# Grouped attention with a routed expert feed-forward and gated residual

A Trainium2 kernel in raw Bass, and a series of changes to it. Each change is traced through the code, then its result is given.

The kernel normalises 64 token tiles, routes each token to one of eight experts and scatters the normalised rows into `xs_dram` by slot. Attention then runs in four block groups on the tensor, vector, scalar and Pool engines. In the two middle groups, with a start at the end of the first group, 72 expert tiles run through `ffn_transpose`, `ffn_up` and `ffn_down`, with `evac_xsT`, `relu` and `evac_y` on the scalar engine and loads and stores on the sync queue. The halves of `xs`, `w1slot`, `hT` and `ysb` alternate by tile, and hand-counted semaphores that are never reset order the handovers. At the end Pool gathers the expert rows from `y_dram`, and a closing loop forms the gated sum and stores it from the two halves of `fin_r`.

## The inputs

The reference program's inputs, by name, type and shape:

~~~text
L0_attn_x: float32 [32, 256, 128]
L0_attn_w_qkvw: float32 [128, 512]
L0_attn_w_out: float32 [128, 128]
L0_ffn_centroids: float32 [8, 128]
L0_ffn_gamma: float32 [8, 128]
L0_ffn_beta: float32 [8, 128]
L0_ffn_W1: float32 [8, 512, 128]
L0_ffn_b1: float32 [8, 512]
L0_ffn_W2: float32 [8, 128, 512]
L0_ffn_b2: float32 [8, 128]
~~~

## The kernel

This version passes the check below.

~~~python
from contextlib import ExitStack
import concourse.bass as bass
from concourse import mybir
F32 = mybir.dt.float32
BF16 = mybir.dt.bfloat16
I32 = mybir.dt.int32
U32 = mybir.dt.uint32
ALU = mybir.AluOpType
ACT = mybir.ActivationFunctionType
AX_X = mybir.AxisListType.X
P = 128
D = 128
B, S = 32, 256
NT = B * S // P
H = 16
NI = 4
NR = 4
C = D // NI
NP = C // 2
SCALE = 2.0 ** -0.5
EPS = 1e-5
E = 8
F = 512
FC = F // P
FT = 72
FTL = FT + 4
W1C = F + FC
GT = 8
NG = NT // GT
NBG = 4
BGT = NT // NBG
HP = NP // 2
N = HP * H
SZ = H * N
NQ = 2 * NI
FFN_BGS = (1, 2)
PER_BG = FT // len(FFN_BGS)
FFN_STEPS = [5, 4] * 4
ZERO_DMAS = -(-FTL * D // SZ)
class Count:
    def __init__(self, sem):
        self.sem, self.n, self.base = sem, 0, 0
    def inc(self, ins):
        ins.then_inc(self.sem, 1)
        self.n += 1
    def wait(self, eng):
        eng.wait_ge(self.sem, self.base + self.n)
    def step(self, eng, ins):
        self.inc(ins)
        self.wait(eng)
    def turn(self, it, per):
        self.start, self.per, self.base = self.n, per, it * per
    def left(self, turns):
        assert self.n - self.start == self.per, (self.n - self.start, self.per)
        self.n, self.base = self.start + turns * self.per, 0
def work_uses(bg, last):
    uses = []
    for q in range(NQ):
        m = q // 2
        if q % 2 == 0 and (m < NI - 1 or not last):
            uses += [(q, "vw", bg * NI + m + 1, j) for j in range(2)]
        if q == 4 and not last:
            uses += [(q, "xT", bg + 1, j) for j in range(4)]
        if q % 2 == 1 and (m < 2 or not last):
            uses += [(q, "qk", bg * NI + m + 2, j) for j in range(2)]
        if q == NQ - 1:
            uses += [(NQ, "oT", bg, j) for j in range(4)]
    return uses
def program(nc, x, w_qkvw, w_out, centroids, gamma, beta, W1, b1, W2, b2, out):
    with ExitStack() as ctx:
        def sb(name, shape, dt=F32):
            return ctx.enter_context(nc.sbuf_tensor(name, shape, dt))
        def sem(name):
            return ctx.enter_context(nc.semaphore(name))
        xs_dram = nc.dram_tensor("xs_dram", [FTL * P, D], F32, kind="Internal").ap()
        y_dram = nc.dram_tensor("y_dram", [FT * P, D], F32, kind="Internal").ap()
        xf = x.rearrange("b s d -> (b s) d")
        outf = out.rearrange("b s d -> (b s) d")
        A = sb("A", [P, SZ])
        Bb = sb("Bb", [P, SZ])
        EXY = sb("EXY", [P, 2, 3, SZ])
        QK = sb("QK", [P, 2, 2, 2, NP, H])
        VW = sb("VW", [P, 2, 2, 2, NP, H])
        x_bg = sb("x_bg", [P, BGT, D])
        xnT = sb("xnT", [P, BGT * P])
        OO = sb("OO", [P, 2 * H * D])
        O = OO[:, 0:H * D].rearrange("p (h c) -> p h c", h=H)
        OT = OO[:, H * D:]
        xhat = sb("xhat", [P, NT * D])
        s_all = xhat
        WW = sb("WW", [P, E * W1C + E * F])
        W1s = WW[:, 0:E * W1C]
        W2s = WW[:, E * W1C:]
        f_all = WW[:, 0:NT * D]
        w1slot = sb("w1slot", [P, 2, W1C])
        xs = sb("xs", [P, 2, D])
        xsT = sb("xsT", [P, 2, P])
        hT = sb("hT", [P, 2, FC, P])
        ysb = sb("ysb", [P, 2, D])
        wq = sb("wq", [P, NI * NR * C])
        wo = sb("wo", [P, NI, D])
        ident = sb("ident", [P, P])
        perm = sb("perm", [P, P])
        tri = sb("tri", [P, P], BF16)
        onesb = sb("onesb", [P, P], BF16)
        ones = sb("ones", [1, P])
        eps = sb("eps", [P, 1])
        b2row = sb("b2row", [1, E * D])
        small = sb("small", [3 * E + E * FC, D])
        smallT = sb("smallT", [P, 3 * E + E * FC])
        cT, gT, bT = (smallT[:, E * n:E * n + E] for n in range(3))
        b1T = smallT[:, 3 * E:]
        RS = sb("RS", [P, NT])
        NM = sb("NM", [P, NT])
        alpha = sb("alpha", [P, NT])
        slot = sb("slot", [P, NT], U32)
        ids = sb("ids", [P, FTL], I32)
        st = sb("st", [P, GT, 6])
        mv = sb("mv", [P, GT, 2])
        dev = sb("dev", [P, GT])
        rs = sb("rs", [P, GT])
        nm = sb("nm", [P, GT])
        rden = sb("rden", [P, N])
        idle = sb("idle", [P, 1])
        osb = sb("osb", [P, 2, N])
        rt = sb("rt", [P, 8, NT])
        r8 = sb("r8", [P, 8, E])
        tot_i = sb("tot_i", [P, E], I32)
        tile_no = sb("tile_no", [P, FTL])
        ids_f = sb("ids_f", [P, FTL])
        flat = EXY[:, :, :, :].rearrange("p a b n -> p (a b n)")
        w1raw = flat[:, 0:E * F].rearrange("p (m d) -> p m d", d=D)
        w2raw = flat[:, E * F:2 * E * F].rearrange("p (e f) -> p e f", f=F)
        x_st = flat[:, 8192:10240].rearrange("p (s k d) -> p s k d", s=2, k=GT)
        xn_st = flat[:, 10240:12288].rearrange("p (s k d) -> p s k d", s=2, k=GT)
        xnT_g = A[:, 0:GT * P]
        zeros = Bb
        scores = OO[:, 0:512].rearrange("p (t e) -> p t e", e=E)
        eq = OO[:, 512:1024].rearrange("p (t e) -> p t e", e=E)
        oh = OO[:, 1024:1536].rearrange("p (t e) -> p t e", e=E)
        cum = [OO[:, 1536 + 512 * n:2048 + 512 * n].rearrange("p (t e) -> p t e", e=E) for n in range(2)]
        ohb = sb("ohb", [P, NT * E], BF16)
        bank = [ctx.enter_context(nc.psum_tensor(f"bank{n}", [P, 512], F32)) for n in range(8)]
        work = bank[0:2]
        sums = bank[2:4]
        hT_ps, xsT_ps, y_ps, out_ps = bank[4:8]
        small_in, w_in, wraw_in = sem("small_in"), sem("w_in"), sem("wraw_in")
        x_in = [sem("x_in0"), sem("x_in1")]
        zeroed, scattered, gathered = sem("zeroed"), sem("scattered"), sem("gathered")
        consts, dve_own = sem("consts"), sem("dve_own")
        pool_own = sem("pool_own")
        smallT_ps, smallT_ready = sem("smallT_ps"), sem("smallT_ready")
        var1, dev1 = sem("var_ready"), sem("dev_ready")
        xn_ready, xnT_ps, xnT_sb = sem("xn_ready"), sem("xnT_ps"), sem("xnT_sb")
        sc_ps, sc_ready = sem("sc_ps"), sem("sc_ready")
        oh_ready, prefix_ps, mx_ready, emx_ready = sem("oh_ready"), sem("prefix_ps"), sem("mx_ready"), sem("emx_ready")
        route_ready, xhat_ready = sem("route_ready"), sem("xhat_ready")
        wT_ps, wT_ready, b1_ps, w1_ready = sem("wT_ps"), sem("wT_ready"), sem("b1_ps"), sem("w1_ready")
        xbg_in, xnb_ready = sem("xbg_in"), sem("xnb_ready")
        filled = {k: sem(k + "_ps") for k in ("qk", "vw", "xT", "oT")}
        ready = {k: sem(k + "_ready") for k in ("qk", "vw", "xT", "oT")}
        s_ready, exp_ready = sem("s_ready"), sem("exp_ready")
        ev0_ready, ev1_ready = sem("ev0_ready"), sem("ev1_ready")
        sum_ready, f_ready = sem("sum_ready"), sem("f_ready")
        proj_ps, proj_ready = sem("proj_ps"), sem("proj_ready")
        xs_in = [sem("xs_in0"), sem("xs_in1")]
        w1_in = [sem("w1_in0"), sem("w1_in1")]
        y_out = [sem("y_out0"), sem("y_out1")]
        xsT_full, xsT_ready = sem("xsT_full"), sem("xsT_ready")
        h_full, h_ready = sem("h_full"), sem("h_ready")
        y_full, y_ready = sem("y_full"), sem("y_ready")
        fx_in = [sem("fx_in0"), sem("fx_in1")]
        fxn_ready, z_ready, g_ready, res_ready = sem("fxn_ready"), sem("z_ready"), sem("g_ready"), sem("res_ready")
        res_out = [sem("res_out0"), sem("res_out1")]
        block = ctx.enter_context(nc.Block())
        def bgs(eng, body):
            body(0, None)
            with eng.Fori(0, len(FFN_BGS)) as turn:
                body(turn + FFN_BGS[0], turn)
            body(NBG - 1, None)
        def ffn_tiles(turn):
            k, steps = 0, []
            for n in FFN_STEPS:
                steps.append([(turn * PER_BG + k + j, turn * (PER_BG // 2), k + j) for j in range(n)])
                k += n
            return steps
        NF = 4 * D
        fin_x = [A[:, n * NF:(n + 1) * NF] for n in range(2)]
        fin_z = [A[:, (2 + n) * NF:(3 + n) * NF] for n in range(2)]
        fin_n = [Bb[:, n * NF:(n + 1) * NF] for n in range(2)]
        fin_r = [Bb[:, (2 + n) * NF:(3 + n) * NF] for n in range(2)]
        def fin_rows(ap, bg, i):
            t0 = i * BGT + bg * 4
            return ap[bass.ds(t0 * P, NF // D * P), :].rearrange("(k p) d -> p k d", p=P)
        @block.sync
        def _(sp):
            def load_x(g, s):
                sp.dma_start(x_st[:, s], xf[bass.ds(g * (GT * P), GT * P), :].rearrange("(k p) d -> p k d", p=P))\
                    .then_inc(x_in[s], 16)
            load_x(0, 0)
            load_x(1, 1)
            sp.dma_start(wq[:, :], w_qkvw).then_inc(w_in, 16)
            for i in range(NI):
                sp.dma_start(wo[C * i:C * i + C, :, :], w_out.rearrange("(j c) n -> c j n", c=C)).then_inc(w_in, 16)
            sp.dma_start(b2row[:, :], b2.rearrange("(a e) d -> a (e d)", a=1)).then_inc(w_in, 16)
            with sp.Fori(0, NG // 2 - 1) as it:
                for s in range(2):
                    sp.wait_ge(xn_ready, it * 2 + s + 1)
                    load_x(it * 2 + s + 2, s)
            def load_bg(bg):
                for k in range(0, BGT, GT):
                    sp.dma_start(x_bg[:, k:k + GT, :], xf[bass.ds(bg * (BGT * P) + k * P, GT * P), :]
                                 .rearrange("(k p) d -> p k d", p=P)).then_inc(xbg_in, 16)
            load_bg(0)
            def load_xs(k, half, j):
                sp.dma_start(xs[:, j % 2, :], xs_dram[bass.ds(k * P, P), :]).then_inc(xs_in[j % 2], 16)
            def load_w1(k, half, j):
                e = sp.value_load(ids[0:1, bass.ds(k, 1)], min_val=0, max_val=E - 1)
                sp.dma_start(w1slot[:, j % 2, :], W1s[:, bass.ds(e * W1C, W1C)]).then_inc(w1_in[j % 2], 16)
            def body(bg, turn):
                if turn is None and bg == NBG - 1:
                    return
                sp.wait_ge(filled["xT"], bg * 4 + 4)
                load_bg(bg + 1)
                if turn is None:
                    sp.wait_ge(route_ready, 2)
                    sp.wait_ge(w1_ready, 1)
                    sp.wait_ge(scattered, 16 * NT)
                    for k in range(2):
                        load_xs(k, 0, k)
                        load_w1(k, 0, k)
                    for k in range(2, 4):
                        sp.wait_ge(xsT_full, k - 1)
                        load_xs(k, 0, k)
                    sp.wait_ge(h_ready, FC)
                    load_w1(2, 0, 2)
                    return
                for steps in ffn_tiles(turn):
                    for k, half, j in steps:
                        sp.wait_ge(xsT_full, k + 3)
                        load_xs(k + 4, half, j + 4)
                        sp.wait_ge(h_ready, (k + 2) * FC)
                        load_w1(k + 3, half, j + 3)
                        sp.wait_ge(y_ready, k + 1)
                        sp.dma_start(y_dram[bass.ds(k * P, P), :], ysb[:, j % 2, :]).then_inc(y_out[j % 2], 16)
            bgs(sp, body)
            def load_fin(bg, i):
                sp.dma_start(fin_x[i % 2].rearrange("p (k d) -> p k d", d=D), fin_rows(xf, bg, i))\
                    .then_inc(fx_in[i % 2], 16)
            def store_fin(bg, i):
                sp.wait_ge(res_ready, bg * NI + i + 1)
                sp.dma_start(fin_rows(outf, bg, i), fin_r[i % 2].rearrange("p (k d) -> p k d", d=D))\
                    .then_inc(res_out[i % 2], 16)
            sp.wait_ge(f_ready, NBG * NQ)
            load_fin(0, 0)
            load_fin(0, 1)
            with sp.Fori(0, NBG - 1) as bg:
                for i in range(NI):
                    store_fin(bg, i)
                    load_fin(bg + (i + 2) // NI, (i + 2) % NI)
            for i in range(NI):
                store_fin(NBG - 1, i)
                if i < 2:
                    load_fin(NBG - 1, i + 2)
            for s in range(2):
                sp.wait_ge(res_out[s], 16 * NBG * NI // 2)
        @block.gpsimd
        def _(pool):
            own = Count(pool_own)
            own.inc(pool.memset(ident[:, :], 0.0))
            own.inc(pool.memset(tri[:, :], 1.0))
            pool.memset(onesb[:, :], 1.0).then_inc(consts, 1)
            pool.memset(ones[:, :], 1.0).then_inc(consts, 1)
            pool.memset(eps[:, :], EPS).then_inc(consts, 1)
            own.wait(pool)
            pool.affine_select(out=ident[:, :], in_=ident[:, :], compare_op=ALU.not_equal, fill=1.0, base=0,
                               pattern=[[-1, P]], channel_multiplier=1).then_inc(consts, 1)
            pool.wait_ge(consts, 4)
            pool.tensor_copy(perm[:, :].rearrange("p (j m) -> p j m", j=4),
                             ident[:, :].rearrange("p (m j) -> p j m", j=4)).then_inc(consts, 1)
            pool.affine_select(out=tri[:, :], in_=tri[:, :], compare_op=ALU.is_gt, fill=0.0, base=0,
                               pattern=[[1, P]], channel_multiplier=-1).then_inc(consts, 1)
            pool.iota(tile_no[:, :], [[1, FTL]], base=0, channel_multiplier=0,
                      allow_small_or_imprecise_dtypes=True).then_inc(consts, 1)
            own.step(pool, pool.memset(zeros[:, :], 0.0))
            flat_xs = xs_dram.rearrange("(p r) d -> p (r d)", p=P)
            per, at = FTL * D, 0
            while at < per:
                n = min(SZ, per - at)
                pool.dma_start(flat_xs[:, at:at + n], zeros[:, 0:n]).then_inc(zeroed, 16)
                at += n
            pool.wait_ge(zeroed, 16 * ZERO_DMAS)
            pool.wait_ge(route_ready, 1)
            pool.wait_ge(xhat_ready, NG)
            for t in range(NT):
                pool.indirect_dma_start(out=xs_dram, out_offset=bass.IndirectOffsetOnAxis(ap=slot[:, t:t + 1], axis=0),
                                        in_=xhat[:, t * D:(t + 1) * D], in_offset=None).then_inc(scattered, 16)
            def ev1(n, q):
                if q % 2 == 0:
                    pool.wait_ge(ready["vw"], n + 2)
                pool.wait_ge(exp_ready, n + 1)
                if not (isinstance(n, int) and n < 2):
                    pool.wait_ge(sum_ready, n - 1)
                m, p0 = (q // 2) % 2, HP * (q % 2)
                pool.tensor_tensor(
                    EXY[:, q % 2, 2, :].rearrange("p (g r h) -> p g r h", g=H, h=H),
                    EXY[:, q % 2, 0, :].rearrange("p (g r h) -> p g r h", g=H, h=H),
                    VW[:, m, 1, 0, p0:p0 + HP, :].rearrange("p r g -> p g r").unsqueeze(3).broadcast_to([P, H, HP, H]),
                    ALU.mult).then_inc(ev1_ready, 1)
            ev1(0, 0)
            def body(bg, turn):
                last = turn is None and bg == NBG - 1
                for q in range(NQ):
                    if not (last and q == NQ - 1):
                        ev1(bg * NQ + q + 1, (q + 1) % NQ)
                    if last:
                        if q == 0:
                            for s in range(2):
                                pool.wait_ge(y_out[s], 16 * (FT // 2))
                            pool.wait_ge(h_full, FT + 1)
                            for s in range(2):
                                pool.wait_ge(w1_in[s], 16 * ((FT + 4) // 2 - s))
                        for t in range(q * NT // NQ, (q + 1) * NT // NQ):
                            pool.indirect_dma_start(out=f_all[:, t * D:(t + 1) * D], out_offset=None, in_=y_dram,
                                                    in_offset=bass.IndirectOffsetOnAxis(ap=slot[:, t:t + 1], axis=0))\
                                .then_inc(gathered, 16)
            bgs(pool, body)
        @block.scalar
        def _(act):
            for n, w in enumerate((centroids, gamma, beta)):
                act.dma_start(small[E * n:E * n + E, :], w).then_inc(small_in, 16)
            act.dma_start(small[3 * E:, :], b1.rearrange("e (c f) -> (e c) f", c=FC)).then_inc(small_in, 16)
            act.dma_start(w1raw, W1.rearrange("e (c p) d -> p (e c) d", p=P)).then_inc(wraw_in, 16)
            act.dma_start(w2raw, W2.rearrange("e n f -> n e f")).then_inc(wraw_in, 16)
            act.wait_ge(smallT_ps, 1)
            act.activation(smallT[:, :], work[0][:, 0:3 * E + E * FC], ACT.Copy).then_inc(smallT_ready, 1)
            def group(g, s, first):
                act.wait_ge(var1, g * 2 + 1)
                act.activation(dev[:, :], mv[:, :, 1], ACT.Sqrt, bias=eps[:, 0:1]).then_inc(dev1, 1)
                for j in range(2):
                    act.wait_ge(xnT_ps, g * 2 + j + 1)
                    if j == 0 and not first:
                        act.wait_ge(sc_ps, g)
                    act.activation(xnT_g[:, 512 * j:512 * j + 512], work[j][:, :], ACT.Copy).then_inc(xnT_sb, 1)
                act.wait_ge(var1, g * 2 + 2)
                act.activation(dev[:, :], mv[:, :, 1], ACT.Sqrt, bias=eps[:, 0:1]).then_inc(dev1, 1)
                act.wait_ge(sc_ps, g + 1)
                act.activation(scores[:, bass.ds(g * GT, GT), :].rearrange("p t e -> p (t e)"), out_ps[:, 0:GT * E],
                               ACT.Copy).then_inc(sc_ready, 1)
            act.wait_ge(consts, 7)
            group(0, 0, True)
            group(1, 1, False)
            with act.Fori(1, NG // 2) as it:
                for s in range(2):
                    group(it * 2 + s, s, False)
            act.wait_ge(mx_ready, 1)
            act.activation(rt[:, 2, :], rt[:, 0, :], ACT.Exp, scale=-1.0).then_inc(emx_ready, 1)
            for u in range(2 * E):
                act.wait_ge(wT_ps, u + 1)
                e = u % E
                dst = W1s[:, e * W1C:e * W1C + F] if u < E else W2s[:, e * F:(e + 1) * F]
                act.activation(dst, work[u % 2][:, :], ACT.Copy).then_inc(wT_ready, 1)
            def normalise(bg):
                act.wait_ge(xbg_in, (bg + 1) * (16 * BGT // GT))
                for k in range(BGT):
                    t = bg * BGT + k
                    ins = act.activation(x_bg[:, k, :], x_bg[:, k, :], ACT.Identity, scale=RS[:, bass.ds(t, 1)],
                                         bias=NM[:, bass.ds(t, 1)])
                ins.then_inc(xnb_ready, 1)
            def evac(kind, n, j, u):
                per = 2 if kind in ("qk", "vw") else 4
                act.wait_ge(filled[kind], n * per + j + 1)
                src = work[u % 2]
                if kind == "xT":
                    if j == 0 and not isinstance(n, int) or isinstance(n, int) and n:
                        act.wait_ge(filled["vw"], n * 2 * NI)
                    tok = xnT[:, :].rearrange("p (h b a) -> p b h a", h=H, a=H)
                    dst = tok[:, 2 * j:2 * j + 2, :, :]
                    src = src[:, :].rearrange("p (b h a) -> p b h a", b=2, h=H)
                elif kind == "oT":
                    if not isinstance(n, int) or n:
                        act.wait_ge(proj_ps, n * NI)
                    dst = OT.rearrange("p (m h a) -> p h m a", h=H, a=4)[:, 4 * j:4 * j + 4, :, :]
                    src = src[:, :].rearrange("p (h m a) -> p h m a", h=4, a=4)
                else:
                    parity = evac.parity
                    if not isinstance(n, int) or n >= 2:
                        act.wait_ge(s_ready if kind == "qk" else f_ready, n * 2 - 2)
                    buf = QK if kind == "qk" else VW
                    hh = H // 2
                    dst = buf[:, parity, :, :, :, hh * j:hh * j + hh].rearrange("p d r c h -> p d (r c) h")
                    src = src[:, :].rearrange("p (h rc d) -> p d rc h", h=hh, d=2)
                act.activation(dst, src, ACT.Copy).then_inc(ready[kind], 1)
            def exp(n, q):
                act.wait_ge(s_ready, n + 1)
                if not (isinstance(n, int) and n < 2):
                    act.wait_ge(sum_ready, n - 1)
                act.activation(EXY[:, q % 2, 0, :], A[:, :], ACT.Exp, scale=SCALE).then_inc(exp_ready, 1)
            def evac_xsT(k, j):
                act.wait_ge(xsT_full, k + 1)
                if not (isinstance(k, int) and k < 2):
                    act.wait_ge(h_full, k - 1)
                act.activation(xsT[:, j % 2, :], xsT_ps[:, 0:P], ACT.Copy).then_inc(xsT_ready, 1)
            def relu(k, j):
                act.wait_ge(h_full, k + 1)
                if not (isinstance(k, int) and k < 2):
                    act.wait_ge(y_full, k - 1)
                for c in range(FC):
                    act.activation(hT[:, j % 2, c, :], hT_ps[:, c * P:(c + 1) * P], ACT.Relu,
                                   bias=w1slot[:, j % 2, F + c:F + c + 1]).then_inc(h_ready, 1)
            def evac_y(k, half, j):
                act.wait_ge(y_full, k + 1)
                act.wait_ge(y_out[j % 2], (half + j // 2) * 16)
                act.activation(ysb[:, j % 2, :], y_ps[:, 0:D], ACT.Copy).then_inc(y_ready, 1)
            normalise(0)
            for j in range(4):
                evac("xT", 0, j, j)
            for n, (kind, c) in enumerate((("qk", 0), ("vw", 0), ("qk", 1))):
                for j in range(2):
                    evac.parity = c % 2
                    evac(kind, c, j, 2 * n + j)
            act.wait_ge(wT_ps, 2 * E)
            exp(0, 0)
            exp(1, 1)
            def body(bg, turn):
                last = turn is None and bg == NBG - 1
                uses = work_uses(bg, last)
                ffn = ffn_tiles(turn) if turn is not None else [[]] * NQ
                for q in range(NQ + 1):
                    for u, (qq, kind, n, j) in enumerate(uses):
                        if qq == q:
                            evac.parity = {0: 1, 1: 0, 2: 0, 3: 1, 4: 1, 5: 0, 6: 0, 7: 1}.get(q)
                            evac(kind, n, j, u)
                    if q == NQ:
                        if turn is None and not last:
                            act.wait_ge(scattered, 16 * NT)
                        for i in range(NI):
                            w = bg * NI + i
                            act.wait_ge(proj_ps, w + 1)
                            act.activation(s_all[:, bass.ds(w * 512, 512)], out_ps[:, :], ACT.Copy)\
                                .then_inc(proj_ready, 1)
                        break
                    for k, half, j in ffn[q]:
                        evac_xsT(k + 2, j + 2)
                        relu(k + 1, j + 1)
                        evac_y(k, half, j)
                    if q == 2 and not last:
                        normalise(bg + 1)
                    if not last or q < NQ - 2:
                        exp(bg * NQ + q + 2, q)
                if turn is None and not last:
                    evac_xsT(0, 0)
                    evac_xsT(1, 1)
                    relu(0, 0)
            bgs(act, body)
            with act.Fori(0, NBG) as bg:
                for i in range(NI):
                    act.wait_ge(fx_in[i % 2], (bg * 2 + i // 2 + 1) * 16)
                    for k in range(4):
                        t = bg * 4 + i * BGT + k
                        ins = act.activation(fin_n[i % 2][:, k * D:(k + 1) * D], fin_x[i % 2][:, k * D:(k + 1) * D],
                                             ACT.Identity, scale=RS[:, bass.ds(t, 1)], bias=NM[:, bass.ds(t, 1)])
                    ins.then_inc(fxn_ready, 1)
                    act.wait_ge(z_ready, bg * NI + i + 1)
                    act.activation(fin_z[i % 2], fin_z[i % 2], ACT.Silu).then_inc(g_ready, 1)
        @block.tensor
        def _(pe):
            pe.wait_ge(consts, 7)
            pe.wait_ge(small_in, 64)
            rows = 3 * E + E * FC
            pe.transpose(work[0][:, 0:rows], small[:, :], ident[0:rows, 0:rows]).then_inc(smallT_ps, 1)
            pe.wait_ge(smallT_ready, 1)
            def group(g, s, first):
                pe.wait_ge(xn_ready, g + 1)
                for j in range(2):
                    if not first:
                        pe.wait_ge(xnT_sb, g * 2 + j - 1)
                    for k in range(4):
                        ins = pe.transpose(work[j][:, k * P:(k + 1) * P], xn_st[:, s, 4 * j + k, :], ident[:, :])
                    ins.then_inc(xnT_ps, 1)
                if not first:
                    pe.wait_ge(sc_ready, g)
                for k in range(GT):
                    if k % 4 == 0:
                        pe.wait_ge(xnT_sb, g * 2 + k // 4 + 1)
                    ins = pe.matmul(out_ps[:, k * E:(k + 1) * E], xnT_g[:, k * P:(k + 1) * P], cT,
                                    start=True, stop=True)
                ins.then_inc(sc_ps, 1)
            group(0, 0, True)
            group(1, 1, False)
            with pe.Fori(1, NG // 2) as it:
                for s in range(2):
                    group(it * 2 + s, s, False)
            pe.wait_ge(oh_ready, 1)
            pe.matmul(sums[0][:, :], tri[:, :], ohb[:, :], start=True, stop=True)
            pe.matmul(sums[1][:, :], onesb[:, :], ohb[:, :], start=True, stop=True).then_inc(prefix_ps, 1)
            pe.wait_ge(wraw_in, 32)
            pe.wait_ge(xnT_sb, 2 * NG)
            for u in range(2 * E):
                if u >= 2:
                    pe.wait_ge(wT_ready, u - 1)
                e = u % E
                for c in range(FC):
                    src = w1raw[:, e * FC + c, :] if u < E else w2raw[:, e, c * P:(c + 1) * P]
                    ins = pe.transpose(work[u % 2][:, c * P:(c + 1) * P], src, ident[:, :])
                ins.then_inc(wT_ps, 1)
            pe.wait_ge(sc_ready, NG)
            for m in range(E * FC):
                e, c = m // FC, m % FC
                ins = pe.matmul(out_ps[:, m:m + 1], W1s[:, e * W1C + c * P:e * W1C + (c + 1) * P], bT[:, e:e + 1],
                                start=True, stop=True)
            ins.then_inc(b1_ps, 1)
            def fill(kind, n, j, u):
                dst = work[u % 2]
                if kind == "xT":
                    if j == 0:
                        pe.wait_ge(xnb_ready, n + 1)
                    for k in range(4):
                        ins = pe.transpose(dst[:, k * P:(k + 1) * P], x_bg[:, 4 * j + k, :], ident[:, :])
                elif kind == "oT":
                    if j == 0:
                        pe.wait_ge(f_ready, n * NQ + NQ)
                    for k in range(4):
                        ins = pe.transpose(dst[:, k * P:(k + 1) * P], O[:, 4 * j + k, :], perm[:, :])
                else:
                    hh, tok = H // 2, xnT[:, :].rearrange("p (h n) -> p h n", h=H)
                    off = fill.i * NR * C + (0 if kind == "qk" else 2 * C)
                    for h in range(hh):
                        ins = pe.matmul(dst[:, h * 2 * C:(h + 1) * 2 * C], tok[:, hh * j + h, :],
                                        wq[:, off:off + 2 * C], start=True, stop=True)
                ins.then_inc(filled[kind], 1)
            def copied(kind, n, j):
                per = 2 if kind in ("qk", "vw") else 4
                pe.wait_ge(ready[kind], n * per + j + 1)
            def sum_keys(n, q):
                pe.wait_ge(ev0_ready, n + 1)
                pe.wait_ge(ev1_ready, n + 1)
                if not (isinstance(n, int) and n < 2):
                    pe.wait_ge(f_ready, n - 1)
                for g in range(H):
                    ins = pe.matmul(sums[q % 2][:, 0:3 * N], ident[:, :], EXY[:, q % 2, :, g * N:(g + 1) * N],
                                    start=(g == 0), stop=(g == H - 1))
                ins.then_inc(sum_ready, 1)
            def ffn_transpose(k, half, j):
                pe.wait_ge(xs_in[j % 2], (half + j // 2 + 1) * 16)
                if not (isinstance(k, int) and k < 1):
                    pe.wait_ge(xsT_ready, k)
                pe.transpose(xsT_ps[:, 0:P], xs[:, j % 2, :], ident[:, :]).then_inc(xsT_full, 1)
            def ffn_up(k, half, j):
                pe.wait_ge(w1_in[j % 2], (half + j // 2 + 1) * 16)
                pe.wait_ge(xsT_ready, k + 1)
                if not (isinstance(k, int) and k < 1):
                    pe.wait_ge(h_ready, k * FC)
                for c in range(FC):
                    ins = pe.matmul(hT_ps[:, c * P:(c + 1) * P], w1slot[:, j % 2, c * P:(c + 1) * P],
                                    xsT[:, j % 2, :], start=True, stop=True)
                ins.then_inc(h_full, 1)
            def ffn_down(k, half, j):
                e = pe.value_load(ids[0:1, bass.ds(k, 1)], min_val=0, max_val=E - 1)
                pe.wait_ge(y_ready, k)
                pe.matmul(y_ps[:, 0:D], ones[:, :], b2row[:, bass.ds(e * D, D)], start=True, stop=False)
                pe.wait_ge(h_ready, (k + 1) * FC)
                for c in range(FC):
                    ins = pe.matmul(y_ps[:, 0:D], hT[:, j % 2, c, :], W2s[:, bass.ds(e * F + c * P, D)],
                                    start=False, stop=(c == FC - 1))
                ins.then_inc(y_full, 1)
            pe.wait_ge(wT_ready, 2 * E)
            pe.wait_ge(w_in, 16 * (2 + NI))
            for j in range(4):
                if j >= 2:
                    copied("xT", 0, j - 2)
                fill("xT", 0, j, j)
            copied("xT", 0, 3)
            for n, (kind, c) in enumerate((("qk", 0), ("vw", 0), ("qk", 1))):
                for j in range(2):
                    if n:
                        copied(*(("qk", 0), ("vw", 0))[n - 1], j)
                    fill.i = c % NI
                    fill(kind, c, j, 2 * n + j)
            sum_ready_first = 0
            sum_keys(sum_ready_first, 0)
            def body(bg, turn):
                last = turn is None and bg == NBG - 1
                uses = work_uses(bg, last)
                if isinstance(bg, int) and bg == 0:
                    before = [("qk", 1, 0), ("qk", 1, 1)]
                else:
                    before = [("oT", bg - 1, 2), ("oT", bg - 1, 3)]
                before += [(kind, n, j) for _, kind, n, j in uses]
                ffn = ffn_tiles(turn) if turn is not None else [[]] * NQ
                for q in range(NQ + 1):
                    for u, (qq, kind, n, j) in enumerate(uses):
                        if qq == q:
                            if kind in ("qk", "vw"):
                                fill.i = (q // 2 + (1 if kind == "vw" else 2)) % NI
                                if fill.i == 0 and j == 0:
                                    pe.wait_ge(ready["xT"], bg * 4 + 8)
                            copied(*before[u])
                            fill(kind, n, j, u)
                    if q == NQ:
                        for i in range(NI):
                            w = bg * NI + i
                            if i == 0:
                                pe.wait_ge(ready["oT"], bg * 4 + 4)
                            if not (isinstance(w, int) and w < 1):
                                pe.wait_ge(proj_ready, w)
                            ot = OT[C * i:C * i + C, :].rearrange("c (j b m) -> c j b m", j=4, b=4)
                            for b in range(4):
                                for j in range(4):
                                    ins = pe.matmul(out_ps[:, b * D:(b + 1) * D], ot[:, j, b, :],
                                                    wo[C * i:C * i + C, j, :], start=(j == 0), stop=(j == 3))
                            ins.then_inc(proj_ps, 1)
                        break
                    for k, half, j in ffn[q]:
                        ffn_transpose(k + 2, half, j + 2)
                        ffn_up(k + 1, half, j + 1)
                        ffn_down(k, half, j)
                    if not last or q < NQ - 1:
                        sum_keys(bg * NQ + q + 1, q + 1)
                if turn is None and not last:
                    ffn_transpose(0, 0, 0)
                    ffn_transpose(1, 0, 1)
                    ffn_up(0, 0, 0)
            bgs(pe, body)
        @block.vector
        def _(dve):
            own = Count(dve_own)
            def group(g, s, it, first):
                dve.wait_ge(x_in[s], (it + 1) * 16)
                for half in range(2):
                    src = x_st if half == 0 else xn_st
                    for k in range(GT):
                        ins = dve.bn_stats(st[:, k, :], src[:, s, k, :])
                    own.inc(ins)
                    own.wait(dve)
                    dve.memset(idle[:, :], 0.0)
                    for k in range(GT):
                        ins = dve.bn_aggr(mv[:, k, :], st[:, k, :])
                    ins.then_inc(var1, 1)
                    dve.wait_ge(dev1, g * 2 + half + 1)
                    own.step(dve, dve.reciprocal(rs[:, :], dev[:, :]))
                    own.step(dve, dve.scalar_tensor_tensor(out=nm[:, :], in0=mv[:, :, 0], scalar=-1.0, in1=rs[:, :],
                                                           op0=ALU.mult, op1=ALU.mult))
                    if half == 0:
                        dve.tensor_copy(RS[:, bass.ds(g * GT, GT)], rs[:, :])
                        dve.tensor_copy(NM[:, bass.ds(g * GT, GT)], nm[:, :])
                        if not first:
                            dve.wait_ge(xnT_ps, g * 2 - 2)
                        for k in range(GT):
                            ins = dve.tensor_scalar(xn_st[:, s, k, :], x_st[:, s, k, :], rs[:, k:k + 1], nm[:, k:k + 1],
                                                    ALU.mult, ALU.add)
                        ins.then_inc(xn_ready, 1)
                        dve.wait_ge(xn_ready, g + 1)
                    else:
                        for k in range(GT):
                            ins = dve.tensor_scalar(xhat[:, bass.ds(g * (GT * D) + k * D, D)], xn_st[:, s, k, :],
                                                    rs[:, k:k + 1], nm[:, k:k + 1], ALU.mult, ALU.add)
                        ins.then_inc(xhat_ready, 1)
            dve.wait_ge(consts, 7)
            group(0, 0, 0, True)
            group(1, 1, 0, True)
            with dve.Fori(1, NG // 2) as it:
                own.turn(it - 1, 12)
                for s in range(2):
                    group(it * 2 + s, s, it, False)
            own.left(NG // 2 - 1)
            dve.wait_ge(sc_ready, NG)
            mx, emx, taken = rt[:, 0, :], rt[:, 2, :], rt[:, 1, :]
            dve.tensor_reduce(mx, scores, AX_X, ALU.max).then_inc(mx_ready, 1)
            dve.wait_ge(mx_ready, 1)
            own.inc(dve.memset(taken, 0.0))
            own.step(dve, dve.tensor_tensor(eq, scores, mx.unsqueeze(2).broadcast_to([P, NT, E]), ALU.is_ge))
            for e in range(E):
                own.inc(dve.tensor_tensor(oh[:, :, e], eq[:, :, e], taken, ALU.is_gt))
                own.step(dve, dve.tensor_tensor(taken, taken, eq[:, :, e], ALU.max))
            dve.tensor_copy(ohb[:, :], oh.rearrange("p t e -> p (t e)")).then_inc(oh_ready, 1)
            dve.wait_ge(prefix_ps, 1)
            in_tile = sums[0][:, :].rearrange("p (t e) -> p t e", e=E)
            of_tile = sums[1][:, :].rearrange("p (t e) -> p t e", e=E)
            own.step(dve, dve.tensor_copy(cum[0], of_tile))
            shift, at = 1, 0
            while shift < NT:
                src, dst = cum[at], cum[1 - at]
                own.inc(dve.tensor_copy(dst[:, 0:shift, :], src[:, 0:shift, :]))
                own.step(dve, dve.tensor_tensor(dst[:, shift:, :], src[:, shift:, :], src[:, 0:NT - shift, :], ALU.add))
                shift, at = 2 * shift, 1 - at
            upto = cum[at]
            own.step(dve, dve.tensor_scalar(tot_i[:, :], upto[:, NT - 1, :], float(P - 1), None, ALU.add))
            own.step(dve, dve.tensor_scalar(tot_i[:, :], tot_i[:, :], P.bit_length() - 1, None, ALU.logical_shift_right))
            tiles, ends, ends2, base = (r8[:, n, :] for n in range(4))
            own.step(dve, dve.tensor_copy(tiles, tot_i[:, :]))
            src, dst = tiles, ends
            for sh in (1, 2, 4):
                own.inc(dve.tensor_copy(dst[:, 0:sh], src[:, 0:sh]))
                own.step(dve, dve.tensor_tensor(dst[:, sh:], src[:, sh:], src[:, 0:E - sh], ALU.add))
                src, dst = dst, (ends2 if dst is ends else ends)
            ends = src
            own.step(dve, dve.tensor_tensor(base, ends, tiles, ALU.subtract))
            own.step(dve, dve.tensor_scalar(base, base, float(P), None, ALU.mult))
            own.step(dve, dve.tensor_tensor(eq, upto, of_tile, ALU.subtract))
            own.step(dve, dve.tensor_tensor(eq, eq, in_tile, ALU.add))
            own.step(dve, dve.tensor_tensor(eq, eq, base.unsqueeze(1).broadcast_to([P, NT, E]), ALU.add))
            own.step(dve, dve.tensor_tensor(eq, eq, oh, ALU.mult))
            own.step(dve, dve.tensor_reduce(rt[:, 3, :], eq, AX_X, ALU.add))
            dve.tensor_copy(slot[:, :], rt[:, 3, :]).then_inc(route_ready, 1)
            own.step(dve, dve.tensor_scalar(ids_f[:, :], tile_no[:, :], ends[:, 0:1], None, ALU.is_ge))
            for e in range(1, E - 1):
                own.step(dve, dve.scalar_tensor_tensor(out=ids_f[:, :], in0=tile_no[:, :], scalar=ends[:, e:e + 1],
                                                       in1=ids_f[:, :], op0=ALU.is_ge, op1=ALU.add))
            dve.tensor_copy(ids[:, :], ids_f[:, :]).then_inc(route_ready, 1)
            dve.wait_ge(emx_ready, 1)
            own.step(dve, dve.tensor_scalar(rt[:, 4, :], emx, 1.0, None, ALU.add))
            own.step(dve, dve.reciprocal(alpha[:, :], rt[:, 4, :]))
            dve.wait_ge(b1_ps, 1)
            w1v = W1s.rearrange("p (e c) -> p e c", e=E)
            own.inc(dve.tensor_tensor(w1v[:, :, F:], out_ps[:, 0:E * FC].rearrange("p (e c) -> p e c", e=E),
                                      b1T.rearrange("p (e c) -> p e c", e=E), ALU.add))
            for e in range(E):
                ins = dve.tensor_scalar(w1v[:, e, 0:F], w1v[:, e, 0:F], gT[:, e:e + 1], None, ALU.mult)
            ins.then_inc(w1_ready, 1)
            def view(t):
                return t.rearrange("p (g r h) -> p g r h", g=H, h=H)
            def keys(t):
                return t.rearrange("p r g -> p g r").unsqueeze(3).broadcast_to([P, H, HP, H])
            def queries(t):
                return t.unsqueeze(1).broadcast_to([P, H, HP, H])
            def scores_of(n, q):
                m, p0 = (q // 2) % 2, HP * (q % 2)
                if q % 2 == 0:
                    dve.wait_ge(ready["qk"], n + 2)
                if not (isinstance(n, int) and n == 0):
                    dve.wait_ge(exp_ready, n)
                for d, dst in ((0, A), (1, Bb)):
                    ins = dve.tensor_tensor(view(dst[:, :]), queries(QK[:, m, d, 0, p0:p0 + HP, :]),
                                            keys(QK[:, m, d, 1, p0:p0 + HP, :]), ALU.mult)
                own.step(dve, ins)
                own.step(dve, dve.tensor_tensor(A[:, :], A[:, :], Bb[:, :], ALU.add))
                half, src = SZ // 2, A
                while half >= N:
                    own.step(dve, dve.tensor_tensor(Bb[:, 0:half], src[:, 0:half], src[:, half:2 * half], ALU.max))
                    half, src = half // 2, Bb
                dve.tensor_tensor(A[:, :].rearrange("p (g n) -> p g n", g=H), A[:, :].rearrange("p (g n) -> p g n", g=H),
                                  Bb[:, 0:N].unsqueeze(1).broadcast_to([P, H, N]), ALU.subtract).then_inc(s_ready, 1)
            def ev0(n, q):
                m, p0 = (q // 2) % 2, HP * (q % 2)
                if q % 2 == 0:
                    dve.wait_ge(ready["vw"], n + 2)
                dve.wait_ge(exp_ready, n + 1)
                if not (isinstance(n, int) and n < 2):
                    dve.wait_ge(sum_ready, n - 1)
                dve.tensor_tensor(view(EXY[:, q % 2, 1, :]), view(EXY[:, q % 2, 0, :]),
                                  keys(VW[:, m, 0, 0, p0:p0 + HP, :]), ALU.mult).then_inc(ev0_ready, 1)
            def finish(bg, q):
                n = bg * NQ + q
                i, m, p0 = q // 2, (q // 2) % 2, HP * (q % 2)
                dve.wait_ge(sum_ready, n + 1)
                bank_ = sums[q % 2]
                own.step(dve, dve.reciprocal(rden[:, :], bank_[:, 0:N]))
                own.step(dve, dve.tensor_tensor(osb[:, :, :], bank_[:, N:3 * N].rearrange("p (d n) -> p d n", d=2),
                                                rden[:, :].unsqueeze(1).broadcast_to([P, 2, N]), ALU.mult))
                if q == 0 and not isinstance(bg, int) or q == 0 and bg:
                    dve.wait_ge(filled["oT"], bg * 4)
                dst = O[:, :, i * C + 2 * p0:i * C + 2 * p0 + 2 * HP].rearrange("p h (r d) -> p d r h", d=2)
                dve.tensor_tensor(dst, osb[:, :, :].rearrange("p d (r h) -> p d r h", h=H),
                                  VW[:, m, :, 1, p0:p0 + HP, :], ALU.mult).then_inc(f_ready, 1)
            dve.wait_ge(zeroed, 16 * ZERO_DMAS)
            scores_of(0, 0)
            scores_of(1, 1)
            ev0(0, 0)
            def body(bg, turn):
                last = turn is None and bg == NBG - 1
                for q in range(NQ):
                    if not last or q < NQ - 2:
                        scores_of(bg * NQ + q + 2, (q + 2) % NQ)
                    if not last or q < NQ - 1:
                        ev0(bg * NQ + q + 1, (q + 1) % NQ)
                    finish(bg, q)
            per = NQ * (2 + 4 + 2)
            body(0, None)
            with dve.Fori(0, len(FFN_BGS)) as turn:
                own.turn(turn, NQ * 8)
                body(turn + FFN_BGS[0], turn)
            own.left(len(FFN_BGS))
            body(NBG - 1, None)
            dve.wait_ge(gathered, 16 * NT)
            dve.wait_ge(proj_ready, NBG * NI)
            with dve.Fori(0, NBG) as bg:
                own.turn(bg, NI)
                for i in range(NI):
                    w = bg * NI + i
                    dve.wait_ge(fxn_ready, w + 1)
                    for k in range(4):
                        t = bg * 4 + i * BGT + k
                        ins = dve.scalar_tensor_tensor(
                            out=fin_z[i % 2][:, k * D:(k + 1) * D], in0=f_all[:, bass.ds(t * D, D)],
                            scalar=alpha[:, bass.ds(t, 1)], in1=fin_n[i % 2][:, k * D:(k + 1) * D],
                            op0=ALU.mult, op1=ALU.add)
                    ins.then_inc(z_ready, 1)
                    dve.wait_ge(g_ready, w + 1)
                    own.step(dve, dve.tensor_tensor(fin_z[i % 2], fin_z[i % 2], s_all[:, bass.ds(w * NF, NF)], ALU.mult))
                    dve.wait_ge(res_out[i % 2], (bg * 2 + i // 2) * 16)
                    dve.tensor_tensor(fin_r[i % 2], fin_z[i % 2], fin_x[i % 2], ALU.add).then_inc(res_ready, 1)
            own.left(NBG)
INS = ['L0_attn_x', 'L0_attn_w_qkvw', 'L0_attn_w_out', 'L0_ffn_centroids', 'L0_ffn_gamma', 'L0_ffn_beta',
       'L0_ffn_W1', 'L0_ffn_b1', 'L0_ffn_W2', 'L0_ffn_b2']
def kernel(**inputs):
    import numpy as np
    import concourse.bacc as bacc
    from concourse.bass_utils import run_bass_kernel_spmd
    nc = bacc.Bacc("TRN2", target_bir_lowering=False, num_devices=1)
    arrays, args = {}, []
    for name in INS:
        a = np.ascontiguousarray(inputs[name])
        arrays[f"in_{name}"] = a
        args.append(nc.dram_tensor(f"in_{name}", a.shape, mybir.dt.from_np(a.dtype), kind="ExternalInput").ap())
    out = nc.dram_tensor("out", inputs["L0_attn_x"].shape, F32, kind="ExternalOutput").ap()
    program(nc, *args, out)
    r = run_bass_kernel_spmd(nc, [arrays], core_ids=[0])
    return r.results[0]["out"]
~~~

## The check

Each version is built for the chip and then run in the instruction-level simulator with its race detector on. The run must end, and the outputs must be finite and agree with the reference within bounds. A version can fail by a data race (a PSUM bank conflict among them), a semaphore race, a deadlock, NaN or inf, wrong values, a read of memory that it has not written, or a refusal by the build. The simulator fills memory that was never written with NaN and refuses most reads of bytes that still belong to an earlier tile.

## Change 1, to the kernel above

~~~diff
--- before.py
+++ after.py
@@ -217,6 +217,9 @@
             def load_w1(k, half, j):
                 e = sp.value_load(ids[0:1, bass.ds(k, 1)], min_val=0, max_val=E - 1)
                 sp.dma_start(w1slot[:, j % 2, :], W1s[:, bass.ds(e * W1C, W1C)]).then_inc(w1_in[j % 2], 16)
+            for s in range(2):
+                sp.sem_inc(y_out[s], 16)
+                sp.sem_inc(res_out[s], 16)
             def body(bg, turn):
                 if turn is None and bg == NBG - 1:
                     return
@@ -241,7 +244,7 @@
                         load_xs(k + 4, half, j + 4)
                         sp.wait_ge(h_ready, (k + 2) * FC)
                         load_w1(k + 3, half, j + 3)
-                        sp.wait_ge(y_ready, k + 1)
+                        sp.wait_ge(y_ready, k + 2)
                         sp.dma_start(y_dram[bass.ds(k * P, P), :], ysb[:, j % 2, :]).then_inc(y_out[j % 2], 16)
             bgs(sp, body)
             def load_fin(bg, i):
@@ -263,7 +266,7 @@
                 if i < 2:
                     load_fin(NBG - 1, i + 2)
             for s in range(2):
-                sp.wait_ge(res_out[s], 16 * NBG * NI // 2)
+                sp.wait_ge(res_out[s], 16 * (1 + NBG * NI // 2))
         @block.gpsimd
         def _(pool):
             own = Count(pool_own)
@@ -404,14 +407,15 @@
             def relu(k, j):
                 act.wait_ge(h_full, k + 1)
                 if not (isinstance(k, int) and k < 2):
-                    act.wait_ge(y_full, k - 1)
+                    act.wait_ge(y_full, k)
                 for c in range(FC):
                     act.activation(hT[:, j % 2, c, :], hT_ps[:, c * P:(c + 1) * P], ACT.Relu,
                                    bias=w1slot[:, j % 2, F + c:F + c + 1]).then_inc(h_ready, 1)
             def evac_y(k, half, j):
-                act.wait_ge(y_full, k + 1)
-                act.wait_ge(y_out[j % 2], (half + j // 2) * 16)
+                act.wait_ge(y_full, k + 2)
+                act.wait_ge(y_out[j % 2], (half + j // 2 + 1) * 16)
                 act.activation(ysb[:, j % 2, :], y_ps[:, 0:D], ACT.Copy).then_inc(y_ready, 1)
+            act.sem_inc(y_ready, 1)
             normalise(0)
             for j in range(4):
                 evac("xT", 0, j, j)
@@ -557,13 +561,14 @@
                 ins.then_inc(h_full, 1)
             def ffn_down(k, half, j):
                 e = pe.value_load(ids[0:1, bass.ds(k, 1)], min_val=0, max_val=E - 1)
-                pe.wait_ge(y_ready, k)
+                pe.wait_ge(y_ready, k + 1)
                 pe.matmul(y_ps[:, 0:D], ones[:, :], b2row[:, bass.ds(e * D, D)], start=True, stop=False)
                 pe.wait_ge(h_ready, (k + 1) * FC)
                 for c in range(FC):
                     ins = pe.matmul(y_ps[:, 0:D], hT[:, j % 2, c, :], W2s[:, bass.ds(e * F + c * P, D)],
                                     start=False, stop=(c == FC - 1))
                 ins.then_inc(y_full, 1)
+            pe.sem_inc(y_full, 1)
             pe.wait_ge(wT_ready, 2 * E)
             pe.wait_ge(w_in, 16 * (2 + NI))
             for j in range(4):
@@ -798,7 +803,7 @@
                     ins.then_inc(z_ready, 1)
                     dve.wait_ge(g_ready, w + 1)
                     own.step(dve, dve.tensor_tensor(fin_z[i % 2], fin_z[i % 2], s_all[:, bass.ds(w * NF, NF)], ALU.mult))
-                    dve.wait_ge(res_out[i % 2], (bg * 2 + i // 2) * 16)
+                    dve.wait_ge(res_out[i % 2], (bg * 2 + i // 2 + 1) * 16)
                     dve.tensor_tensor(fin_r[i % 2], fin_z[i % 2], fin_x[i % 2], ALU.add).then_inc(res_ready, 1)
             own.left(NBG)
 INS = ['L0_attn_x', 'L0_attn_w_qkvw', 'L0_attn_w_out', 'L0_ffn_centroids', 'L0_ffn_gamma', 'L0_ffn_beta',
~~~

The change gives y_out, res_out, y_full and y_ready one extra count at the start (16 for the DMA semaphores) and raises most of the waits on them by that count. Two things are to be checked: whether every y_dram row the gathers read has been stored once Pool passes its wait on y_out, and whether each other wait on the four semaphores still names the event it guarded.

`sp.sem_inc(y_out[s], 16)` gives each y_out 16, and Pool still waits for `16 * (FT // 2)` = 576, so 35 stores per half are certain: tiles 0 to 69. Pool also waits for 608 on w1_in[0], all 38 even loads. The last, for tile 74, is issued at k = 71, behind the store of tile 70. Both transfers span 128 rows, so 16 engines. The Trainium skill ("DMA: Bandwidth & Descriptors") states that an engine's completion increment lands only after all its earlier writes, so tile 70 has landed. Eight expert counts totalling 64 tiles round up to at most 71 tiles; slot never points into tile 71. The gathers also overwrite W2s, which `ffn_down(71)` reads, but Pool's `ev1` for n = 25 comes first and waits for exp(25), which the scalar engine issues behind evac_y(71).

y_full is now one plus finished tiles: relu's k means `ffn_down(k - 2)`, evac_y's k + 2 means `ffn_down(k)`. y_ready likewise: k + 2 before the store means `evac_y(k)`, k + 1 in ffn_down means `evac_y(k - 1)`. The waits of evac_y on y_out and of the vector engine on res_out each rise by the 16 added, and the final 144 is 16 plus eight stores. Every event is kept.

Verdict: it passes the check.

Result: the version passed the check.

## Change 2, to the kernel above

~~~diff
--- before.py
+++ after.py
@@ -409,9 +409,10 @@
                     act.activation(hT[:, j % 2, c, :], hT_ps[:, c * P:(c + 1) * P], ACT.Relu,
                                    bias=w1slot[:, j % 2, F + c:F + c + 1]).then_inc(h_ready, 1)
             def evac_y(k, half, j):
-                act.wait_ge(y_full, k + 1)
-                act.wait_ge(y_out[j % 2], (half + j // 2) * 16)
+                act.wait_ge(y_full, k + 2)
+                act.wait_ge(y_out[j % 2], (half + j // 2 + 1) * 16)
                 act.activation(ysb[:, j % 2, :], y_ps[:, 0:D], ACT.Copy).then_inc(y_ready, 1)
+            act.sem_inc(y_ready, 1)
             normalise(0)
             for j in range(4):
                 evac("xT", 0, j, j)
~~~

The change increments y_ready once on the scalar engine before normalise(0) and raises the waits of evac_y on y_full and y_out by one tile's count. Two things are to be checked: whether y_full and y_out can reach every count that evac_y waits for, and whether each store to y_dram reads its half of ysb only after evac_y has written that tile there.

y_full gains one count per `ffn_down`, 72 in all. evac_y(0) now waits for 2, which `ffn_down(1)` can give: it needs y_ready >= 1, met by `act.sem_inc(y_ready, 1)`, and relu(1), which precedes evac_y(0) on the scalar engine. At the other end evac_y(71) asks for 73, which y_full never reaches. That is a fault, but tile 0 comes long before it. On y_out, evac_y(0) waits for (0 + 0 + 1) * 16 = 16, and only the store of tile 0 adds those 16.

That store sits behind `sp.wait_ge(y_ready, k + 1)`, which is 1 for tile 0. The extra increment alone meets it, so the sync queue issues the store as soon as its xs and w1slot steps are through. Meanwhile evac_y(0), the first writer of half 0 of ysb, is held until the same store has completed. The store therefore has to read `ysb[:, 0, :]` before anything has been written there, and the kernel reads uninitialised memory.

Verdict: it reads memory that it has not written, or goes out of bounds.

Result: the version read memory that it had not written, or went out of bounds.

~~~text
RuntimeError: Attempt to read data for sbuf tensor ysb (id: 20) accessed memory that's uninitialized
~~~

## Change 3, to the kernel above

~~~diff
--- before.py
+++ after.py
@@ -73,7 +73,7 @@
         def sem(name):
             return ctx.enter_context(nc.semaphore(name))
         xs_dram = nc.dram_tensor("xs_dram", [FTL * P, D], F32, kind="Internal").ap()
-        y_dram = nc.dram_tensor("y_dram", [FT * P, D], F32, kind="Internal").ap()
+        y_dram = nc.dram_tensor("y_dram", [FTL * P, D], F32, kind="Internal").ap()
         xf = x.rearrange("b s d -> (b s) d")
         outf = out.rearrange("b s d -> (b s) d")
         A = sb("A", [P, SZ])
@@ -232,14 +232,14 @@
                     for k in range(2, 4):
                         sp.wait_ge(xsT_full, k - 1)
                         load_xs(k, 0, k)
-                    sp.wait_ge(h_ready, FC)
+                    sp.wait_ge(h_full, 1)
                     load_w1(2, 0, 2)
                     return
                 for steps in ffn_tiles(turn):
                     for k, half, j in steps:
                         sp.wait_ge(xsT_full, k + 3)
                         load_xs(k + 4, half, j + 4)
-                        sp.wait_ge(h_ready, (k + 2) * FC)
+                        sp.wait_ge(h_full, k + 2)
                         load_w1(k + 3, half, j + 3)
                         sp.wait_ge(y_ready, k + 1)
                         sp.dma_start(y_dram[bass.ds(k * P, P), :], ysb[:, j % 2, :]).then_inc(y_out[j % 2], 16)
~~~

The change sizes y_dram by FTL tiles and makes the sync queue wait on h_full, where it waited on h_ready, before load_w1. Two things are to be checked: whether the gathers read only rows of y_dram that were stored, and whether every reader of a w1slot half, matmul or activation, is done with it when load_w1 refills it.

The sync queue stores tiles 0 to 71, and y_dram now has FTL = 76 tiles, so four tiles are never stored. slot is an expert's base plus a rank within it. The eight counts sum to 64 * 128 tokens, and rounding each up to tiles gives fewer than 72, so at most 71. Every slot is below 71 * 128. Pool waits for 16 * 36 on both y_out semaphores, which is all 72 stores. The gathers read stored rows only.

A half of w1slot has two readers. `ffn_up` reads columns 0 to 511, and relu reads `w1slot[:, j % 2, F + c:F + c + 1]`, columns 512 to 515, as its bias. `sp.wait_ge(h_full, 1)` is met by the last matmul of `ffn_up(0)`. relu(0) starts on that same count, through `act.wait_ge(h_full, k + 1)`. So `load_w1(2, 0, 2)`, which rewrites all 516 columns of half 0, and the four activations of relu(0) are released together, with nothing between them. The load can overwrite a bias that an activation is reading: a data race on w1slot.

Verdict: it fails with a data race.

Result: the version failed with a data race.

~~~text
RaceCondition: Single-core race (core 0)
WRITE(w1slot) without proper synchronization with prior op READ(w1slot) which is Activation instruction #147, but this WRITE is only synchronized with Activation instructions through #145. The current op is SDMA packets on HWDGE queue of SP (qSPDynamicHW) engines 0,1,2,3,4,5,6,7,8,9,10,11,12,13,14,15 (#24 on engine 0).
Prior Instruction I-2315 : ACT Activation wait:S[h_full]>=1 out=[dt.float32@hT_set:[[1024, 128], [1, 128]]] in=[dt.float32@bank4_set:[[512, 128], [1, 128]], dt.float32@w1slot_set+512:[[1032, 128], [1, 1]], 1, 0] func=ActivationFunctionType.Relu  update:S[h_ready]++1
[cut]
~~~

## Change 4, on top of change 1

~~~diff
--- before.py
+++ after.py
@@ -319,7 +319,7 @@
                     if last:
                         if q == 0:
                             for s in range(2):
-                                pool.wait_ge(y_out[s], 16 * (FT // 2))
+                                pool.wait_ge(y_out[s], 16 * (1 + FT // 2))
                             pool.wait_ge(h_full, FT + 1)
                             for s in range(2):
                                 pool.wait_ge(w1_in[s], 16 * ((FT + 4) // 2 - s))
@@ -561,7 +561,7 @@
                 ins.then_inc(h_full, 1)
             def ffn_down(k, half, j):
                 e = pe.value_load(ids[0:1, bass.ds(k, 1)], min_val=0, max_val=E - 1)
-                pe.wait_ge(y_ready, k + 1)
+                pe.wait_ge(y_ready, k)
                 pe.matmul(y_ps[:, 0:D], ones[:, :], b2row[:, bass.ds(e * D, D)], start=True, stop=False)
                 pe.wait_ge(h_ready, (k + 1) * FC)
                 for c in range(FC):
~~~

The change raises Pool's wait on y_out before the gathers by 16 and lowers the wait of ffn_down on y_ready by one. Two things are to be checked: whether evac_y(k - 1) has finished reading y_ps before the first matmul of ffn_down(k) writes it, and whether each y_out semaphore reaches the count that Pool waits for.

y_ready holds one extra count from `act.sem_inc(y_ready, 1)`, so `pe.wait_ge(y_ready, k)` is met by evac_y(0) through evac_y(k - 2). Take k = 1: the wait for 1 is met from the start. In that step the tensor engine runs `ffn_transpose(3)`, which needs evac_xsT(2), then `ffn_up(2)`, which needs relu(1), then the bias matmul of `ffn_down(1)`. On the scalar engine evac_xsT(2) and relu(1) both come before evac_y(0), so neither says that evac_y(0) is done. evac_y(0) waits for y_full >= 2, that is `ffn_down(0)`, and for the 16 that y_out[0] starts with. Its read of y_ps and the bias matmul's write to it are unordered.

y_ps is one bank, and both accesses cover partitions 0 to 127, so the two engines can meet in bank 6. The `start=True` matmul can also overwrite the sum being copied. Most later k have the same gap.

On Pool's side, 16 plus 36 stores of 16 make 592 on each y_out, exactly `16 * (1 + FT // 2)`. That count is reached; the bank conflict on y_ps is what breaks.

Verdict: it fails with a data race.

Result: the version failed with a data race.

~~~text
PsumBankConflict: PSUM bank conflict (core 0): Activation READ(bank6) and the earlier PE WRITE(bank6) both use PSUM bank 6, partitions 0-31, and nothing orders them: the earlier instruction is PE instruction #697 and engine Activation is only synchronized with PE instructions through #691. Two engines may not access one 2048-byte PSUM bank within the same 32-partition quadrant at the same time, reads included and whether or not their bytes overlap (here partitions 0-127 on PE and 0-127 on Activation): the bank is one single-ported RAM per partition and the hardware does not arbitrate. On trn2 the NEFF runs to completion and NRT reports TRAINIUM_NC_ERROR_TYPE_PSUM_COLLISION (NRT_EXEC_COMPLETED_WITH_ERR, code 1004), a colliding read can return corrupted data and a colliding Activation or DVE write is mostly dropped; measured for every pairing of a PE write, an Activation read or write and a DVE read or write in one block, clean across quadrants and across banks. Order the two with a semaphore wait, or put them on different banks. (neuron-cc's scheduler fences such pairs, in a pass concourse does not run; Tile serializes the accesses to each PSUM bank.)
[cut]
~~~

## Change 5, on top of change 1

~~~diff
--- before.py
+++ after.py
@@ -319,7 +319,7 @@
                     if last:
                         if q == 0:
                             for s in range(2):
-                                pool.wait_ge(y_out[s], 16 * (FT // 2))
+                                pool.wait_ge(y_out[s], 16 * (1 + FT // 2))
                             pool.wait_ge(h_full, FT + 1)
                             for s in range(2):
                                 pool.wait_ge(w1_in[s], 16 * ((FT + 4) // 2 - s))
@@ -803,7 +803,7 @@
                     ins.then_inc(z_ready, 1)
                     dve.wait_ge(g_ready, w + 1)
                     own.step(dve, dve.tensor_tensor(fin_z[i % 2], fin_z[i % 2], s_all[:, bass.ds(w * NF, NF)], ALU.mult))
-                    dve.wait_ge(res_out[i % 2], (bg * 2 + i // 2 + 1) * 16)
+                    dve.wait_ge(res_out[i % 2], (bg * 2 + i // 2) * 16)
                     dve.tensor_tensor(fin_r[i % 2], fin_z[i % 2], fin_x[i % 2], ALU.add).then_inc(res_ready, 1)
             own.left(NBG)
 INS = ['L0_attn_x', 'L0_attn_w_qkvw', 'L0_attn_w_out', 'L0_ffn_centroids', 'L0_ffn_gamma', 'L0_ffn_beta',
~~~

The change raises Pool's wait on y_out before the gathers by 16 and lowers the vector engine's wait on res_out by 16. Two things are to be checked: whether each y_out semaphore reaches the count that Pool waits for, and whether the earlier store from a half of fin_r has finished reading it before the vector engine writes that half again.

Each y_out starts with 16 from `sp.sem_inc(y_out[s], 16)`. The sync queue stores 72 tiles, 36 per half, and each adds 16, so each semaphore ends at 592. Pool waits for `16 * (1 + FT // 2)`, which is 16 * 37 = 592. The count is reached, and only when all 36 stores of that half have landed.

res_out also starts at 16, so the wait for `(bg * 2 + i // 2) * 16` admits one unfinished store from the half. For w = bg * 4 + i that store is w - 2. Before writing fin_r the vector engine has waited for w + 1 on fxn_ready, and the scalar engine raises that after its fx_in wait for load w. The sync queue issues load w directly after store w - 2. Both have 128 as their slowest dimension, so each uses all 16 engines. The Trainium skill ("DMA: Bandwidth & Descriptors") states that on one engine's queue a completed later descriptor means the earlier one has finished reading. The full fx_in count therefore proves that store w - 2 is done with fin_r. For w = 0 and 1 no earlier store exists.

Verdict: it passes the check.

Result: the version passed the check.

## Change 6, on top of change 1

~~~diff
--- before.py
+++ after.py
@@ -319,7 +319,7 @@
                     if last:
                         if q == 0:
                             for s in range(2):
-                                pool.wait_ge(y_out[s], 16 * (FT // 2))
+                                pool.wait_ge(y_out[s], 16 * (1 + FT // 2))
                             pool.wait_ge(h_full, FT + 1)
                             for s in range(2):
                                 pool.wait_ge(w1_in[s], 16 * ((FT + 4) // 2 - s))
~~~

The change raises by 16 the count of each y_out semaphore for which Pool waits before the gathers. Two things are to be checked: whether y_out reaches that count without needing anything that Pool issues after the wait, and whether that count means that every store to y_dram has landed before the first gather reads it.

Just before this wait Pool issues `ev1(bg * NQ + q + 1, ...)` with n = 25, which waits for 26 on exp_ready, that is exp(25). The scalar engine issues exp(25) at q = 7 of group 2, behind evac_y(71), and its queue is strict FIFO. So when Pool arrives at y_out, all 72 tiles are already in ysb or stored. The last store needs xsT_full >= 74 from `ffn_transpose(73)`, h_ready >= 73 * FC from relu(72), and y_ready >= 73. `ffn_transpose(73)` and relu(72) precede `ffn_down(71)` and evac_y(71) on their engines, and y_ready is one plus 72. None of them needs a gather or a later ev1.

Each y_out receives 16 from `sp.sem_inc(y_out[s], 16)` and 16 from each of 36 stores, tiles of one parity. The sum is 592, and `16 * (1 + FT // 2)` is 592. As this is the total, no store can be missing or partly landed when it is reached. Pool waits on both semaphores before its first gather, so all 72 tiles of y_dram are in place.

Verdict: it passes the check.

Result: the version passed the check.

## Change 7, on top of change 6

~~~diff
--- before.py
+++ after.py
@@ -407,7 +407,7 @@
             def relu(k, j):
                 act.wait_ge(h_full, k + 1)
                 if not (isinstance(k, int) and k < 2):
-                    act.wait_ge(y_full, k)
+                    act.wait_ge(y_full, k - 1)
                 for c in range(FC):
                     act.activation(hT[:, j % 2, c, :], hT_ps[:, c * P:(c + 1) * P], ACT.Relu,
                                    bias=w1slot[:, j % 2, F + c:F + c + 1]).then_inc(h_ready, 1)
~~~

The change lowers by one the count of y_full for which relu waits before it writes hT. Two things are to be checked: whether ffn_down(k - 2) has finished reading its half of hT before relu(k) writes that half, and whether that order also holds where one turn of the loop in bgs hands over to the next.

y_full holds one extra count, so `act.wait_ge(y_full, k - 1)` in relu(k) by itself covers only `ffn_down(k - 3)`. The scalar engine works per tile in the order evac_xsT(k + 2), relu(k + 1), evac_y(k). So relu(k) belongs to the step of tile k - 1 and follows evac_y(k - 2) on the same in-order queue. evac_y(k - 2) has waited for y_full >= k, one plus the k - 1 tiles 0 to k - 2. That increment is attached to the last matmul of `ffn_down(k - 2)`, and matmuls complete in program order, so all four reads of the hT half are over.

A turn covers PER_BG = 36 tiles, an even number, so the halves go on alternating. relu(36) is issued in the step of tile 35, behind evac_y(34), which waited for 36 and so for `ffn_down(34)`. relu(37), the first relu of the next turn, comes behind evac_y(35), which waited for 37 and so for `ffn_down(35)`. The counts are not reset between turns. relu(0) and relu(1) write halves that nothing has read yet.

Verdict: it passes the check.

Result: the version passed the check.
